# A change to a kernel

A Trainium2 kernel in raw Bass. Each change is traced through the code before it is run; then its result is given, and at the end why.

## The inputs

From the reference program:

~~~python
kernel_name = 'mk_prb_d1_jaxref_r4_4aa810'
~~~

The reference program's inputs, by name, type and shape:

~~~text
L0_attn_hidden_states: float32 [4, 1024, 512]
L0_attn_Wq: float32 [512, 2048]
L0_attn_bq: float32 [2048]
L0_attn_Wcmp: float32 [512, 1]
L0_attn_bcmp: float32 [1]
L0_attn_Wk: float32 [512, 128]
L0_attn_bk: float32 [128]
L0_attn_Wv: float32 [512, 128]
L0_attn_bv: float32 [128]
L0_attn_Wlk: float32 [512, 2048]
L0_attn_blk: float32 [2048]
L0_attn_Wlv: float32 [512, 2048]
L0_attn_blv: float32 [2048]
L0_attn_qn_w: float32 [128]
L0_attn_kn_w: float32 [128]
L0_attn_Wo: float32 [2048, 512]
L0_attn_bo: float32 [512]
L0_ffn_input2: float32 [512, 512]
L0_ffn_scale: float32 []
L0_ffn_scale1: float32 []
~~~

## The kernel

This version passes the check below. Parts that the changes do not touch are left out, as marked.

~~~python
from contextlib import ExitStack
import concourse.bass as bass
from concourse import mybir
F32 = mybir.dt.float32
F32R = mybir.dt.float32r
BF16 = mybir.dt.bfloat16
F8 = mybir.dt.float8e4
ALU = mybir.AluOpType
ACT = mybir.ActivationFunctionType
NB, SEQ, HID, NH, D = 4, 1024, 512, 16, 128
NT = SEQ // 128
KT = HID // 128
# ... lines 13 to 18 stand in the diff
RMS_EPS = 128 * 1e-6
# ... lines 20 to 33 stand in the diff
    "d_a0 d_a1 d_a2 d_a3 d_a4 d_a5 d_a6 d_a7 d_o0 d_o1 d_o2 d_o3 d_o4 d_o5 d_o6 d_o7"
).split()
def units_of(u):
    return [u] if u % 8 == 0 else [u - 1, u] if u % 2 == 0 else [u, u - 1]
def width(u):
    return 32 * (u % 8 + 1)
def nloc(u):
    return 128 if u % 8 == 0 else 256
# ... lines 42 to 47 left out
def tile_base(t):
    return t - AHEAD if t < 8 else 14 + 6 * (t - 8) if t < 16 else 64 * (t // 8 - 1) + 9 + 7 * (t % 8)
LAGS = {"stats": (0, 0, 0), "power": (0, 0, 0), "norm": (1, 1, 1), "turn": (2, 2, 3), "hi": (2, 2, 3), "lo": (2, 2, 3),
        "max": (2, 2, 3), "ew": (3, 3, 4), "wm": (3, 3, 4), "et": (3, 4, 8), "park": (3, 3, 4)}
BLOCK_LAGS = {"kv": (4, 5, 7), "put": (4, 5, 7), "rope": (5, 5, 7), "turn": (6, 7, 9), "hi": (6, 7, 9), "lo": (6, 7, 9)}
def tile_at(s, stage):
    for t in range(NTT):
        early = 2 if stage == "et" and t >= 8 and t % 8 == 7 else 0
        if tile_base(t) + LAGS[stage][min(t // 4, 2)] - early == s:
            return t
    return None
def block_at(s, stage):
    for k in range(NTT // 4):
        late = 2 if k >= 2 and k % 2 == 0 else 0
        if tile_base(4 * k + 3) + BLOCK_LAGS[stage][min(k, 2)] + late == s:
# ... lines 63 to 70 stand in the diff
def ffn_at(s, lag):
    for t in range(NTT):
        if ffn_base(t) + lag == s:
            return t
    return None
def weight_chunks():
    out = [("w", 0, c, c - AHEAD) for c in range(6)]
# ... lines 78 to 84 left out
CHUNKS = weight_chunks()
# ... lines 86 to 93 left out
def build(nc, x, Wq, bq, Wcmp, bcmp, Wk, bk, Wv, bv, Wlk, blk, Wlv, blv, qnw, knw, Wo, bo,
# ... lines 95 to 100 left out
    with ctx:
        S = {name: ctx.enter_context(nc.semaphore("s_" + name)) for name in SIGNALS}
        xh = sb("xh", [128, NT, KT, 128], F32R)
        xl = sb("xl", [128, NT, KT, 128], F32R)
        xsh = sb("xsh", [128, KT, 128], F32R)
        xsl = sb("xsl", [128, KT, 128], F32R)
        ini = sb("ini", [128, 2, 512])
        wr = sb("wr", [128, 2, 512])
        wh = sb("wh", [128, 2, KT, 768], F32R)
        wl = sb("wl", [128, 2, KT, 768], F32R)
        woh = sb("woh", [128, 2, 512], F32R)
        wol = sb("wol", [128, 2, 512], F32R)
        acc = sb("acc", [128, NT, 512])
# ... lines 114 to 119 left out
        tA = sb("tA", [128, 2, NT, 64])
        tB = sb("tB", [128, 2, NT, 64])
        cA = sb("cA", [128, 2, 64])
        cB = sb("cB", [128, 2, 64])
        wqk = sb("wqk", [128, 64])
        P = sb("P", [128, 2, 2, 512])
# ... lines 126 to 140 left out
        a8 = sb("a8", [128, 4, 512], F8)
        b8 = sb("b8", [128, 4, 512], F8)
# ... lines 143 to 145 left out
        w2q = sb("w2q", [128, KT, 512], BF16)
        et = sb("et", [128, KT, 128])
        wkv = sb("wkv", [128, KT, 256])
# ... lines 149 to 151 left out
        wcb = sb("wcb", [128, 512])
        bob = sb("bob", [128, 512])
        br = sb("br", [128, 2, 2, 2, 128])
        cst = sb("cst", [128, C_N])
        minus1 = sb("minus1", [128, 128])
        junk = sb("junk", [128, 128], BF16)
# ... lines 158 to 165 stand in the diff
        eg = sb("eg", [128, 2, 128])
        wm = sb("wm", [128, 32])
        sm = sb("sm", [128, 16])
        smt = sb("smt", [128, 2, 12])
        st = sb("st", [128, 2, 12])
        mh = sb("mh", [128, 4])
# ... lines 172 to 179 left out
        isc = sb("isc", [128, 5])
        bcm = sb("bcm", [128, 1])
        wrow = P[:, 1, 0, 0:256]
# ... lines 183 to 185 left out
        bS2 = ctx.enter_context(nc.psum_tensor("bS", [128, 2, 512], F32))
# ... lines 187 to 195 left out
            return ap.bitcast(F32)
        def rows(t):
            return acc[:, t, :] if t < 8 else ini[:, t % 2, :]
        def rows_loaded(e, t):
            if t < 8:
                e.wait_ge(S["d_a%d" % t], 16)
# ... lines 202 to 208 stand in the diff
            p = 2 - u % 2
            return w[:, :, 0:p + 1:p, :]
        def logits_of(t):
            return (bY if t >= FIRST_TILES else bS[1])[:, 0:128]
        def out_of(u):
            return bQK if u == NU - 1 else bY
# ... lines 215 to 230 left out
        def weights_there(e, gi, parts):
            if gi < NG:
                e.wait_ge(S["split"], w_index(gi, parts[-1]) + 1)
            else:
                e.wait_ge(S["d_%s%d" % ("q" if parts[0] == 0 else "v", gi % 2)], 32 * len(parts) * (gi // 2 - 3))
        def wo_there(e, gi):
            if gi < NG:
                e.wait_ge(S["wolo"], o_index(gi, 1) + 1)
            else:
                e.wait_ge(S["d_h"], 64 * (gi - NG + 1))
        def run_sync(e):
            def load_chunk(q):
                kind, gi, c, _ = CHUNKS[q]
# ... lines 244 to 251 left out
                if kind == "o":
# ... lines 253 to 267 left out
            def keep_wo(gi, c):
                e.wait_ge(S["wolo"], o_index(gi, c) + 1)
                e.dma_start(kepto[gi, c, 0], f32(woh[:, c, :])).then_inc(S["d_ko"], 16)
                e.dma_start(kepto[gi, c, 1], f32(wol[:, c, :])).then_inc(S["d_ko"], 16)
            def fetch_w(gi, c):
# ... lines 273 to 277 left out
                landed = S["d_%s%d" % ("q" if c < 4 else "v", gi % 2)]
                for n, half in enumerate(w_halves(gi, c)):
                    e.dma_start(f32(half), kept_of(gi % NG, c, n)).then_inc(landed, 16)
            def fetch_wo(gi):
                e.wait_ge(S["wo"], 8 * gi)
                e.wait_ge(S["d_ko"], 16 * 4 * NG)
                for c in range(2):
                    e.dma_start(f32(woh[:, c, :]), kepto[gi % NG, c, 0]).then_inc(S["d_h"], 16)
                    e.dma_start(f32(wol[:, c, :]), kepto[gi % NG, c, 1]).then_inc(S["d_h"], 16)
            def load_bias(gi):
                g = gi % NG
                if gi >= 2:
                    e.wait_ge(S["raw"], 8 * (gi - 1))
                for j, w in enumerate((bq, blk)):
                    for h in range(2):
                        o = g * 256 + h * 128
                        src = w[o:o + 128].rearrange("(a d) -> a d", a=1).broadcast_to([128, 128])
# ... lines 295 to 314 stand in the diff
                e.wait_ge(S["init"], ffn_pos(t) + 1)
                e.dma_start(inis[t], ini[:, t % 2, :]).then_inc(S["d_is"], 16)
            def park_x(t):
                e.wait_ge(S["lo_x"], t + 1)
                e.dma_start(xs[t, 0], pair(f32(xsh[:, :, :]))).then_inc(S["d_xs"], 16)
                e.dma_start(xs[t, 1], pair(f32(xsl[:, :, :]))).then_inc(S["d_xs"], 16)
            def fetch_x(t):
                u = t // 8 * 64 - 8 + t % 8
                e.wait_ge(S["qk"], u + 1)
                e.wait_ge(S["v"], u + 1)
                e.wait_ge(S["d_xs"], 32 * (t - 7))
                e.dma_start(pair(f32(xh[:, t % 8])), xs[t, 0]).then_inc(S["d_r%d" % (t % 8)], 16)
                e.dma_start(pair(f32(xl[:, t % 8])), xs[t, 1]).then_inc(S["d_r%d" % (t % 8)], 16)
            def store(u):
# ... lines 329 to 337 stand in the diff
                for n, w in enumerate((a8, b8)):
# ... lines 339 to 359 stand in the diff
            load_acc(2)
            load_chunk(0)
            load_chunk(1)
            load_acc(3)
            load_acc(4)
            e.dma_start(wkv[:, :, 0:128], Wk.rearrange("(k p) n -> p k n", p=128)).then_inc(S["d_kv"], 16)
            e.dma_start(wkv[:, :, 128:256], Wv.rearrange("(k p) n -> p k n", p=128)).then_inc(S["d_kv"], 16)
            e.dma_start(bkv[:, 0:128], bk.rearrange("(a n) -> a n", a=1)).then_inc(S["d_kv"], 16)
            e.dma_start(bkv[:, 128:256], bv.rearrange("(a n) -> a n", a=1)).then_inc(S["d_kv"], 16)
# ... lines 369 to 373 left out
            e.dma_start(wrow[:, 0:128], bc(qnw, 128)).then_inc(S["d_t"], 16)
            e.dma_start(wrow[:, 128:256], bc(knw, 128)).then_inc(S["d_t"], 16)
            e.dma_start(tA[:, 1], tabs[0]).then_inc(S["d_t"], 16)
            e.dma_start(tB[:, 1], tabs[1]).then_inc(S["d_t"], 16)
            e.dma_start(cA[:, :, :], ctabs[0]).then_inc(S["d_t"], 16)
            e.dma_start(cB[:, :, :], ctabs[1]).then_inc(S["d_t"], 16)
            load_chunk(4)
            load_chunk(5)
            load_bias(0)
            e.dma_start(bob[:, :], bc(bo, 512)).then_inc(S["d_3"], 16)
            e.dma_start(blT[:, :], blv.rearrange("(h d) -> d h", d=128),
                        allow_slow_non_contiguous=True).then_inc(S["d_3"], 16)
            qnext = 6
# ... lines 387 to 394 stand in the diff
                    park_x(tile_at(s, "park"))
                if u6 is not None and (u6 // 8) % 8 == 7 and s < NU:
                    store(u6)
                if u8 is not None and (u8 // 8) % 8 == 7 and u8 + 8 < NU:
                    load_acc(u8 // 64 * 8 + 8 + u8 % 8)
# ... lines 400 to 404 left out
                for kind, gi, c, split_at in CHUNKS:
                    if kind == "w" and max(split_at, 0) + 2 == s:
                        keep(gi, c)
                    if kind == "o" and split_at + 2 == s:
                        keep_wo(gi, c)
                if s >= 56 and s % 8 < 6 and s // 8 + 1 < NU // 8:
                    fetch_w(s // 8 + 1, s % 8)
                if s % 8 == 6 and 0 < s // 8 + 1 < NU // 8:
                    load_bias(s // 8 + 1)
# ... lines 414 to 426 stand in the diff
                    load_ini(t)
            for u in range(NU - 7, NU):
# ... lines 429 to 435 stand in the diff
                if u < 8:
                    e.wait_ge(S["lo_x"], u + 1)
                elif u // 8 % NG == 0:
                    e.wait_ge(S["d_r%d" % (u % 8)], 32 * (u // 64))
            def proj_qk(u, half):
# ... lines 441 to 447 left out
                for kt in (0, 1) if half == 0 else (2, 3):
                    a, al = xh[:, i, kt, :], xl[:, i, kt, :]
                    b, bl = wh[:, w, kt, 0:512], wl[:, w, kt, 0:512]
                    e.matmul(bQK[:, :], a, b, start=kt == 0, stop=False)
                    e.matmul(bQK[:, :], a, bl, start=False, stop=False)
                    last = e.matmul(bQK[:, :], al, b, start=False, stop=kt == 3)
                if half == 1:
                    last.then_inc(S["qk"], 1)
            def proj_v(u):
# ... lines 457 to 462 left out
                for kt in range(KT):
                    a, al = xh[:, i, kt, :], xl[:, i, kt, :]
                    b, bl = wh[:, w, kt, 512:768], wl[:, w, kt, 512:768]
                    e.matmul(bVC[:, 0:256], a, b, start=kt == 0, stop=False)
                    e.matmul(bVC[:, 0:256], a, bl, start=False, stop=False)
                    last = e.matmul(bVC[:, 0:256], al, b, start=False, stop=kt == KT - 1)
# ... lines 469 to 477 left out
            def scores(u, h):
                b, i, C = u // 64, u % 8, width(u)
                if h == 0:
                    e.wait_ge(S["lo_qk"], u + 1)
                    if u == 0:
                        e.wait_ge(S["eg"], FIRST_TILES)
                    if b == 0 and i % 4 == 0:
                        e.wait_ge(S["lo_ck"], i // 4 + 1)
# ... lines 486 to 496 left out
            def turn_p(u):
                nb = u % 8 // 4 + 1
                for h in range(2):
# ... lines 500 to 509 left out
                    for n in range(nb):
# ... lines 511 to 535 left out
            def out_proj(u, h):
# ... lines 537 to 549 left out
                if h == 1:
                    last.then_inc(S["wo"], 1)
                    free["Y"] = ("acc", u + 1)
            def turn_x(t):
                e.wait_ge(S["xn"], t + 1)
                if free["T"]:
                    e.wait_ge(S[free["T"][0]], free["T"][1])
                for kt in range(KT):
                    last = e.transpose(bT[:, kt * 128:(kt + 1) * 128], xt[:, t % XR, kt * 128:(kt + 1) * 128], ident)
                last.then_inc(S["xt"], 1)
                free["T"] = ("lo_x", t + 1)
            def logits(t):
                e.wait_ge(S["dg"], t + 1)
                if t >= FIRST_TILES:
                    e.wait_ge(S[free["Y"][0]], free["Y"][1])
                    free["Y"] = ("eg", t + 1)
                elif t:
                    e.wait_ge(S["eg"], t)
                e.matmul(logits_of(t), minus1[:, :], dg[:, :], start=True, stop=True).then_inc(S["bc"], 1)
            def entries(t):
                e.wait_ge(S["wm"], t + 1)
# ... lines 571 to 573 left out
                for kt in range(KT):
                    last = e.matmul(entries_of(t)[:, kt * 32:(kt + 1) * 32], xt[:, t % XR, kt * 128:(kt + 1) * 128], wm[:, :],
                                    start=True, stop=True)
                last.then_inc(S["et"], 1)
                free[bank] = ("put_et", t + 1)
            def entries_ffn(t, f):
                e.wait_ge(S["wm"], t + 1)
                e.wait_ge(S[free["T"][0]], free["T"][1])
                e.wait_ge(S["q8"], 4 + ffn_pos(f) + 1)
                e.wait_ge(S[free["Y"][0]], free["Y"][1])
                for kt in range(KT):
                    c = slice(kt * 128, (kt + 1) * 128)
                    m = e.matmul(entries_of(t)[:, kt * 32:(kt + 1) * 32], xt[:, t % XR, c], wm[:, :], start=True, stop=True)
                    if kt == KT - 1:
                        m.then_inc(S["et"], 1)
                    last = e.matmul(bY[:, :], q8[:, ffn_pos(f) % QR, c], w2q[:, kt, :], start=kt == 0, stop=kt == KT - 1)
                last.then_inc(S["ff"], 1)
                free["T"] = ("put_et", t + 1)
                free["Y"] = ("init", ffn_pos(f) + 1)
            def ckv(k):
                e.wait_ge(S["put_et"], 4 * k + 4)
                e.wait_ge(S[free["Y"][0]], free["Y"][1])
                if k == 0:
                    e.wait_ge(S["d_kv"], 16 * 4)
                    e.wait_ge(S["nb"], 1)
                for kt in range(KT):
                    e.matmul(bY[:, 0:256], et[:, kt, :], wkv[:, kt, :], start=kt == 0, stop=False)
                e.matmul(bY[:, 0:256], minus1[0:1, :], bkv[:, :], start=False, stop=True).then_inc(S["kv"], 1)
                free["Y"] = ("lo_cv", k + 1)
            def turn_ck(k):
                e.wait_ge(S["cks"], k + 1)
                e.wait_ge(S[free["T"][0]], free["T"][1])
                e.transpose(bT[:, 0:128], ckr[:, 0:128], ident).then_inc(S["ct"], 1)
                free["T"] = ("lo_ck", k + 1)
            def ffn(t):
                e.wait_ge(S["q8"], 4 + ffn_pos(t) + 1)
                e.wait_ge(S[free["Y"][0]], free["Y"][1])
                for kt in range(KT):
                    last = e.matmul(bY[:, :], q8[:, ffn_pos(t) % QR, kt * 128:(kt + 1) * 128], w2q[:, kt, :],
                                    start=kt == 0, stop=kt == KT - 1)
                last.then_inc(S["ff"], 1)
                free["Y"] = ("init", ffn_pos(t) + 1)
            e.wait_ge(S["d_c"], 16)
            for s in range(FIRST, 0):
# ... lines 618 to 620 left out
                if tile_at(s, "et") is not None:
                    entries(tile_at(s, "et"))
                if block_at(s, "kv") is not None:
                    ckv(block_at(s, "kv"))
            for s in range(NU):
# ... lines 626 to 628 left out
                if block_at(s, "turn") is not None:
                    turn_ck(block_at(s, "turn"))
# ... lines 631 to 635 left out
                if block_at(s, "kv") is not None:
                    ckv(block_at(s, "kv"))
                if tile_at(s, "et") is not None and ffn_at(s, 3) is not None:
                    entries_ffn(tile_at(s, "et"), ffn_at(s, 3))
                elif tile_at(s, "et") is not None:
                    entries(tile_at(s, "et"))
                elif ffn_at(s, 3) is not None:
                    ffn(ffn_at(s, 3))
# ... lines 644 to 687 left out
        def run_scalar(e):
# ... lines 689 to 701 left out
            def hi_p(u):
                nb = u % 8 // 4 + 1
# ... lines 704 to 706 left out
                e.activation(flat(pch[:, 0:nb]), bP[1][:, 0:nb * 256], ACT.Copy).then_inc(S["hi_p"], 1)
# ... lines 708 to 744 left out
            def hi_c(u):
# ... lines 746 to 748 left out
                if u == 0:
                    e.wait_ge(S["bl"], 1)
# ... lines 751 to 754 left out
            def hi_wo(q):
                gi, c = CHUNKS[q][1:3]
                e.wait_ge(S["d_w%d" % (q % 2)], 16 * LANDED[q])
                if gi >= 1:
                    e.wait_ge(S["wo"], 8 * gi)
                    e.wait_ge(S["d_ko"], 64 * gi)
                e.activation(woh[:, c, :], wr[:, q % 2, :], ACT.Copy).then_inc(S["wohi"], 1)
            def hi_x(t):
                e.wait_ge(S["xt"], t + 1)
                if t >= 9:
                    e.wait_ge(S["d_xs"], 32 * (t - 8))
# ... lines 766 to 775 stand in the diff
                e.activation(b8[:, slot8(t), :], bT[:, :], ACT.Copy, scale=isc[:, 2:3],
                             saturate=False).then_inc(S["b8"], 1)
            def cast_w2(kt):
                e.wait_ge(S["d_u%d" % (kt % 3)], 16 * (kt // 3 + 1))
# ... lines 780 to 786 stand in the diff
                e.wait_ge(S["wl"], t + 1)
                if t == 0:
                    e.wait_ge(S["d_c"], 16)
                if t >= 1:
                    e.wait_ge(S["bc"], t)
                e.activation(dg[:, :], ident, ACT.Copy, scale=smt[:, t % 2, 2:3]).then_inc(S["dg"], 1)
            def exp_w(t):
                e.wait_ge(S["eg"], t + 1)
                if t >= 2:
                    e.wait_ge(S["wm"], t - 1)
                e.activation(eg[:, t % 2, :], eg[:, t % 2, :], ACT.Exp, scale=-1.0, bias=smt[:, t % 2, 3:4], accum_out=smt[:, t % 2, 4:5])
                e.activation(smt[:, t % 2, 5:6], smt[:, t % 2, 2:3], ACT.Exp, bias=smt[:, t % 2, 3:4]).then_inc(S["ew"], 1)
            def put_et(t):
                e.wait_ge(S["et"], t + 1)
                if t >= 4:
                    e.wait_ge(S["kv"], t // 4)
                e.activation(et[:, :, (t % 4) * 32:(t % 4 + 1) * 32], entries_of(t).rearrange("p (k c) -> p k c", k=KT),
# ... lines 804 to 815 left out
            def hi_ck(k):
# ... lines 817 to 820 left out
                c = slice((k % 2) * 128, (k % 2 + 1) * 128)
                if b == 0:
                    dst = qkh[:, :, 3 + k % 2, :]
                    src = bT[:, 0:128].unsqueeze(1).broadcast_to([128, 2, 128])
# ... lines 825 to 827 left out
            e.dma_start(wcb[:, :], Wcmp.rearrange("n a -> a n").broadcast_to([128, 512])).then_inc(S["d_g"], 16)
            e.dma_start(bcm[:, :], bc(bcmp, 1)).then_inc(S["d_g"], 16)
            e.dma_start(isc[:, 0:1], bc(sc0, 1)).then_inc(S["d_s"], 16)
            e.dma_start(isc[:, 1:2], bc(sc1, 1)).then_inc(S["d_s"], 16)
            e.wait_ge(S["ones"], 1)
            e.activation(junk[:, 0:1], mh[:, 0:1], ACT.Exp)
            for s in range(FIRST, 0):
                if tile_at(s, "ew") is not None:
                    exp_w(tile_at(s, "ew"))
                if tile_at(s, "hi") is not None:
                    hi_x(tile_at(s, "hi"))
                    cast_x(tile_at(s, "hi"))
                if tile_at(s, "norm") is not None:
                    diagonal(tile_at(s, "norm"))
                if tile_at(s, "et") is not None:
                    put_et(tile_at(s, "et"))
                if block_at(s, "put") is not None:
                    put_kv(block_at(s, "put"))
            for s in range(NU):
# ... lines 847 to 849 left out
                if block_at(s, "hi") is not None:
                    hi_ck(block_at(s, "hi"))
                if tile_at(s, "hi") is not None:
                    hi_x(tile_at(s, "hi"))
                    cast_x(tile_at(s, "hi"))
                if block_at(s, "put") is not None:
                    put_kv(block_at(s, "put"))
                if tile_at(s, "et") is not None:
                    put_et(tile_at(s, "et"))
# ... lines 859 to 884 left out
                if s in W2_STEPS:
                    cast_w2(W2_STEPS.index(s))
# ... lines 887 to 911 left out
        def run_vector(e):
# ... lines 913 to 935 left out
            def neg_r(u):
                e.wait_ge(S["r4"], u + 1)
                e.tensor_scalar(ngr[:, u % 4], r4[:, u % 4, 0:4:2], -1.0, None, ALU.mult,
                                ALU.bypass).then_inc(S["ngr"], 1)
            def mask_cmp(u):
                d_ = bS2[:, :, 256 + width(u) - 32:256 + width(u)]
                e.wait_ge(S["s"], 2 * u + 2)
                e.tensor_tensor(d_, d_, cst[:, C_M32:C_M32 + 32].unsqueeze(1).broadcast_to([128, 2, 32]),
# ... lines 944 to 953 left out
            def neg_max(u):
# ... lines 955 to 960 left out
                else:
                    e.wait_ge(S["r4"], u + 1)
                    by, first, r = -1.0, ALU.mult, r4[:, u % 4, 0:4:2]
                e.scalar_tensor_tensor(out=nm[:, u % 4], in0=m, scalar=by, in1=r.unsqueeze(2).broadcast_to([128, 2, 2]),
                                       op0=first, op1=ALU.mult).then_inc(S["nm"], 1)
# ... lines 966 to 977 left out
            def sums(u):
                e.wait_ge(S["s8"], u + 1)
                e.wait_ge(S["el"], 2 * u + 2)
                e.tensor_scalar(rs[:, u % 4], su[:, u % 4], 1e-9, None, ALU.max, ALU.bypass).then_inc(S["rs0"], 1)
            def inverse(u):
                e.wait_ge(S["s8"], u + 1)
                e.wait_ge(S["el"], 2 * u + 2)
                if u % 8 == 0:
                    e.wait_ge(S["rs0"], u // 8 + 1)
# ... lines 987 to 994 left out
            def add_out(u):
                a = acc[:, u % 8, :]
                e.wait_ge(S["wo"], u + 1)
                if (u // 8) % 8 != 0:
                    e.wait_ge(S["acc"], u - 7)
                elif u < 64:
                    e.wait_ge(S["xn"], u + 1)
                else:
                    e.wait_ge(S["bo"], u // 64 * 8 + u % 8 - 7)
                e.tensor_tensor(a, out_of(u)[:, :], a, ALU.add).then_inc(S["acc"], 1)
# ... lines 1005 to 1008 left out
            def norm_stats(t):
                rows_loaded(e, t)
                if t >= 2:
                    e.wait_ge(S["xn"], t - 1)
                e.bn_stats(st[:, t % 2, 0:6], rows(t)).then_inc(S["bs"], 1)
                e.wait_ge(S["bs"], t + 1)
                e.bn_aggr(st[:, t % 2, 6:8], st[:, t % 2, 0:6]).then_inc(S["ba"], 1)
                e.wait_ge(S["ba"], t + 1)
                e.tensor_scalar(st[:, t % 2, 8:9], st[:, t % 2, 7:8], 1e-5, None, ALU.add, ALU.bypass).then_inc(S["xv"], 1)
            def normalise(t):
                xs = xt[:, t % XR, :]
# ... lines 1020 to 1026 stand in the diff
                if t >= 2:
                    e.wait_ge(S["ew"], t - 1)
                e.tensor_tensor_reduce(junkd[:, :], xs, wcb[:, :], 1.0, bcm[:, 0:1], ALU.mult, ALU.add,
                                       smt[:, t % 2, 2:3]).then_inc(S["wl"], 1)
            def lo_x(t):
                hi, lo = (xh[:, t], xl[:, t]) if t < 8 else (xsh[:, :, :], xsl[:, :, :])
                e.wait_ge(S["b8"], t + 1)
                if t >= 9:
                    e.wait_ge(S["d_xs"], 32 * (t - 8))
                e.tensor_tensor(pair(lo), bT[:, :], f32(pair(hi)), ALU.subtract).then_inc(S["lo_x"], 1)
            def group_max(t):
                e.wait_ge(S["bc"], t + 1)
                if t >= 2:
                    e.wait_ge(S["ew"], t - 1)
                e.tensor_tensor_reduce(eg[:, t % 2, :], logits_of(t), cst[:, C_MG:C_MG + 128], 1.0, -GONE, ALU.add, ALU.min,
                                       smt[:, t % 2, 3:4]).then_inc(S["eg"], 1)
            def excess(n):
                if n < KT:
                    e.wait_ge(S["c8"], n + 1)
# ... lines 1046 to 1056 stand in the diff
                e.tensor_scalar(qb[:, :], b, 120.0, -120.0, ALU.min, ALU.max).then_inc(S["qb"], 1)
                e.wait_ge(S["qb"], n + 1)
                e.tensor_tensor(qb[:, :], b, qb[:, :], ALU.subtract).then_inc(S["qd"], 1)
            def rejoin(n):
                dst = w2q[:, n, :] if n < KT else q8[:, (n - KT) % QR, :]
                e.wait_ge(S["qd"], n + 1)
                if n >= KT + QR:
                    e.wait_ge(S["ff"], n - KT - QR + 1)
                e.scalar_tensor_tensor(out=dst, in0=qb[:, :], scalar=2.0, in1=qa[:, :], op0=ALU.mult,
                                       op1=ALU.add).then_inc(S["qs"], 1)
            def weights4(t):
                e.wait_ge(S["ew"], t + 1)
                e.reciprocal(smt[:, t % 2, 10:11], smt[:, t % 2, 4:5]).then_inc(S["re"], 1)
                e.wait_ge(S["re"], t + 1)
                if t >= 1:
                    e.wait_ge(S["et"], t)
                e.tensor_scalar(wm[:, :], cst[:, C_SEL:C_SEL + 32], smt[:, t % 2, 10:11], smt[:, t % 2, 5:6], ALU.mult,
                                ALU.mult).then_inc(S["wm"], 1)
# ... lines 1075 to 1081 stand in the diff
                e.scalar_tensor_tensor(out=a, in0=bY[:, :], scalar=isc[:, 4:5], in1=a, op0=ALU.mult,
                                       op1=ALU.add).then_inc(S["init"], 1)
            def lo_p(u):
                n = (u % 8 // 4 + 1) * 256
                e.wait_ge(S["hi_p"], u + 1)
                nb = u % 8 // 4 + 1
                e.tensor_tensor(flat(pcl[:, 0:nb]), bP[1][:, 0:n], f32(flat(pch[:, 0:nb])),
                                ALU.subtract).then_inc(S["lo_p"], 1)
            def lo_cv(k):
                b = k // 2
                e.wait_ge(S["css"], k + 1)
                e.tensor_tensor(cvl[:, b % 2, k % 2, :], bY[:, 128:256], f32(cvh[:, b % 2, k % 2, :]),
                                ALU.subtract).then_inc(S["lo_cv"], 1)
            def rope_ck(k):
# ... lines 1096 to 1102 stand in the diff
                e.tensor_tensor(ckr[:, 64:128], ckr[:, 64:128], wqk[:, :], ALU.mult).then_inc(S["crest"], 1)
                e.wait_ge(S["cm"], k + 1)
                e.tensor_tensor(ckr[:, 0:64], ct[:, 0, :], ct[:, 1, :], ALU.add).then_inc(S["cadd"], 1)
                e.wait_ge(S["ckp"], k + 1)
                e.wait_ge(S["cadd"], k + 1)
                e.wait_ge(S["crest"], k + 1)
                e.tensor_scalar(ckr[:, 0:128], ckr[:, 0:128], sm[:, 14:15], None, ALU.mult,
                                ALU.bypass).then_inc(S["cks"], 1)
            def lo_ck(k):
                e.wait_ge(S["hi_ck"], k + 1)
                if k < 2:
                    lo, hi = qkl[:, :, 3 + k, :], qkh[:, :, 3 + k, :]
                    src = bT[:, 0:128].unsqueeze(1).broadcast_to([128, 2, 128])
                else:
                    c = slice((k % 2) * 128, (k % 2 + 1) * 128)
                    lo, hi, src = ckl[:, c], ckh[:, c], bT[:, 0:128]
                e.tensor_tensor(lo, src, f32(hi), ALU.subtract).then_inc(S["lo_ck"], 1)
            for s in range(FIRST, 0):
                if tile_at(s, "stats") is not None:
                    norm_stats(tile_at(s, "stats"))
                if s == FIRST + 1:
                    e.wait_ge(S["d_s"], 16 * 2)
                    e.tensor_scalar(isc[:, 2:4], isc[:, 0:2], 0.5, None, ALU.mult, ALU.bypass)
                    e.reciprocal(sm[:, 14:16], isc[:, 0:2]).then_inc(S["rsc"], 1)
                    e.wait_ge(S["rsc"], 1)
                    e.tensor_tensor(isc[:, 4:5], sm[:, 14:15], sm[:, 15:16], ALU.mult).then_inc(S["isc"], 1)
                if s == FIRST + 1:
                    e.wait_ge(S["d_g"], 16 * 2)
                if s == FIRST + 2:
                    e.wait_ge(S["d_c"], 16)
# ... lines 1133 to 1138 stand in the diff
                    normalise(tile_at(s, "norm"))
                if tile_at(s, "max") is not None:
                    group_max(tile_at(s, "max"))
# ... lines 1142 to 1149 stand in the diff
                    lo_ck(block_at(s, "lo"))
                if u2 is not None:
                    mask_max(u2, 0)
                    mask_cmp(u2)
                    max8(u2, 0)
                    mask_max(u2, 1)
# ... lines 1156 to 1162 left out
                if ffn_at(s, 3) is not None:
                    init(ffn_at(s, 3))
                if block_at(s, "put") is not None:
                    lo_cv(block_at(s, "put"))
# ... lines 1167 to 1194 left out
                if tile_at(s, "wm") is not None:
                    weights4(tile_at(s, "wm"))
                if block_at(s, "rope") is not None:
                    rope_ck(block_at(s, "rope"))
# ... lines 1199 to 1204 left out
                if ffn_at(s, 0) is not None:
                    excess(KT + ffn_pos(ffn_at(s, 0)))
                if ffn_at(s, 1) is not None:
                    rejoin(KT + ffn_pos(ffn_at(s, 1)))
                if s - 1 in W2_STEPS:
                    excess(W2_STEPS.index(s - 1))
                    rejoin(W2_STEPS.index(s - 1))
                if s == 0:
                    e.wait_ge(S["d_3"], 32)
                    e.tensor_scalar(blT[:, :], blT[:, :], 0.5, None, ALU.mult, ALU.bypass).then_inc(S["bl"], 1)
# ... lines 1215 to 1242 left out
        def run_gpsimd(e):
# ... lines 1244 to 1253 left out
            def power_ck(k):
                e.wait_ge(S["cke"], k + 1)
                e.tensor_tensor(sm[:, 14:15], sm[:, 13:14], mh[:, 0:1], ALU.pow).then_inc(S["ckp"], 1)
            def rope_rest(u):
                kr = raw[:, u % 2, :, 1, 64:128]
                e.wait_ge(S["sq"], u + 1)
                e.tensor_tensor(kr, kr, wqk[:, :].unsqueeze(1).broadcast_to([128, 2, 64]),
                                ALU.mult).then_inc(S["krest"], 1)
# ... lines 1262 to 1268 left out
            def normalise_p(u, h):
# ... lines 1270 to 1276 left out
                    e.wait_ge(S["rs"], u + 1)
                    e.wait_ge(S["sub"], u + 1)
                e.tensor_scalar(pl, pl, rs[:, u % 4, h, 1:2], 0.5, ALU.mult, ALU.mult)
                e.tensor_scalar(pc, pc, rs[:, u % 4, h, 0:1], 0.5, ALU.mult, ALU.mult).then_inc(S["norm"], 1)
            def rope_b(u):
                e.wait_ge(S["raw"], u + 1)
# ... lines 1283 to 1289 stand in the diff
                                           tB[:, :, u % 8, d_].unsqueeze(1).broadcast_to([128, 2, 2, 32]), ALU.mult)
                last.then_inc(S["t2"], 1)
                e.tensor_tensor(t1[:, :, :, :], raw[:, u % 2, :, :, 0:64],
                                tA[:, :, u % 8, :].unsqueeze(1).broadcast_to([128, 2, 2, 64]), ALU.mult).then_inc(S["t1"], 1)
            def split(q):
                _, gi, c, _ = CHUNKS[q]
# ... lines 1296 to 1302 left out
                e.tensor_scalar(h_, src, 1.0, 1.0, ALU.mult, ALU.mult).then_inc(S["sh"], 1)
                e.wait_ge(S["sh"], w_index(gi, c) + 1)
                e.tensor_tensor(l_, src, f32(h_), ALU.subtract).then_inc(S["split"], 1)
            def add_bo(t):
                a = acc[:, t % 8, :]
                if t < 8:
                    e.wait_ge(S["acc"], 56 + t + 1)
                    e.wait_ge(S["d_3"], 32)
                else:
                    e.wait_ge(S["d_a%d" % (t % 8)], 16 * (t // 8 + 1))
                e.tensor_tensor(a, a, bob[:, :], ALU.add).then_inc(S["bo0" if t < 8 else "bo"], 1)
            def quant_nan(n):
                dst = w2q[:, n, :] if n < KT else q8[:, (n - KT) % QR, :]
# ... lines 1316 to 1318 left out
                e.tensor_scalar(qn[:, :], dst, BIG / 450.0, 0.0, ALU.mult, ALU.mult).then_inc(S["qn"], 1)
                e.wait_ge(S["qn"], n + 1)
                e.tensor_tensor(dst, dst, qn[:, :], ALU.add).then_inc(S["q8"], 1)
            def new_ck(b, n):
                e.wait_ge(S["lo_ck"], 2 * b + n + 1)
                e.wait_ge(S["s"], 2 * (64 * b - 1) + 2)
                for dst, src in ((qkh, ckh), (qkl, ckl)):
# ... lines 1326 to 1351 stand in the diff
            e.wait_ge(S["ones"], 1)
            for s in range(FIRST, LAST):
                u0, u2 = unit_at(s, 0), unit_at(s, 2)
                if u2 is not None and u2 % 64 == 63 and u2 + 1 < NU:
                    new_ck(u2 // 64 + 1, 0)
                if u0 is not None:
# ... lines 1358 to 1361 left out
                if ffn_at(s, 2) is not None:
                    quant_nan(KT + ffn_pos(ffn_at(s, 2)))
                if s - 2 in W2_STEPS:
                    quant_nan(W2_STEPS.index(s - 2))
                if block_at(s, "rope") is not None:
                    power_ck(block_at(s, "rope"))
                if s < 0 and tile_at(s, "power") is not None:
                    power_x(tile_at(s, "power"))
                if s < 0:
# ... lines 1371 to 1376 stand in the diff
                    power_qk(u0)
                if u2 is not None:
                    keep_8(u2)
                    normalise_p(u2, 0)
                    normalise_p(u2, 1)
                if s >= 0 and tile_at(s, "power") is not None:
# ... lines 1383 to 1389 left out
                if s >= 64 and s // 64 < NB and 3 <= s % 64 < 11:
# ... lines 1391 to 1428 left out
def kernel(**inputs):
# ... lines 1430 to 1438 left out
    for name, v in given.items():
# ... lines 1440 to 1442 left out
        args.append(nc.dram_tensor("in_" + name, a.shape, mybir.dt.from_np(a.dtype), kind="ExternalInput").ap())
    out = nc.dram_tensor("out_0", (NB, SEQ, HID), F32, kind="ExternalOutput").ap()
# ... lines 1445 to 1447 left out
~~~

## The check

Each version is built for the chip and then run in the instruction-level simulator with its race detector on. The run must end, and the outputs must be finite and agree with the reference within bounds. A version can fail by a data race, a semaphore race, a deadlock, NaN or inf, wrong values, a read of memory that it has not written, or a refusal by the build. The simulator fills memory that was never written with NaN and refuses most reads of bytes that still belong to an earlier tile.

## Change 1, to the kernel above

~~~diff
--- before.py
+++ after.py
@@ -13,6 +13,7 @@
 NG = NH // 2
 NU = NB * NG * NT
 NTT = NB * NT
+NL = 16
 NEG = -1e30
 GONE = -3e38
 BIG = 3.4e38
@@ -20,14 +21,14 @@
 SQD = float(D) ** 0.5
 XR, QR = 4, 2
 C_ID, C_MK, C_MG, C_SEL, C_M32, C_N = 0, 128, 512, 640, 672, 704
-AHEAD = 9
+AHEAD = 8
 FIRST_TILES = 7
 FIRST, LAST = -AHEAD, NU + 6
 SIGNALS = (
     "tr qk v s ptl ptc c wo xt bc et kv ct ff "
     "kscale hi_qk pl hi_p lo_p lo_cv sq el es put_v hi_c wohi hi_x b8 ew put_et css hi_ck c8 "
     "lo_qk rs raw t1 krest add ngr mc m8 ttr mr nm lo_c acc wolo bs ba xv xn wl dg lo_x "
-    "eg re wm init nb cke cm crest cadd cks lo_ck bl rsc isc wk tab rs0 "
+    "eg re wm init nb cke cm crest cadd cks lo_ck bl rsc isc wk tab ctab rs0 "
     "r4 rstd ckp norm t2 sh split bo bo0 ones newck e8 s8 sub sqs qb qd qs qn q8 "
     "d_c d_s d_g d_3 d_t d_kv d_w0 d_w1 d_k0 d_k1 d_ko d_q0 d_q1 d_v0 d_v1 d_h d_f d_e0 d_e1 d_e2 d_e3 d_80 d_81 d_82 d_b0 d_b1 d_xs d_i0 d_i1 d_is d_u0 d_u1 d_u2 "
     "d_r0 d_r1 d_r2 d_r3 d_r4 d_r5 d_r6 d_r7 "
@@ -63,8 +64,8 @@
             return k
     return None
 def ffn_base(t):
-    return 64 * (NB - 1) + 6 + 7 * t if t < 8 else tile_base(t) + 5
-W2_STEPS = (5, 8, 10, 13)
+    return 64 * (NB - 1) + 2 + 7 * t // 2 if t < NL else tile_base(t) + 5
+W2_STEPS = (66, 68, 70, 72)
 FFN_ORDER = sorted(range(NTT), key=ffn_base)
 def ffn_pos(t):
     return FFN_ORDER.index(t)
@@ -158,8 +159,8 @@
         xs = nc.dram_tensor("xs", (NTT, 2, 128, 512), F32, kind="Internal").ap()
         kept = nc.dram_tensor("kept", (NG, 6, 2, 128, 512), F32, kind="Internal").ap()
         kepto = nc.dram_tensor("kepto", (NG, 2, 2, 128, 512), F32, kind="Internal").ap()
-        part = nc.dram_tensor("part", (NT, 128, 512), F32, kind="Internal").ap()
-        eights = nc.dram_tensor("eights", (NT, 2, 128, 512), F8, kind="Internal").ap()
+        part = nc.dram_tensor("part", (NL, 128, 512), F32, kind="Internal").ap()
+        eights = nc.dram_tensor("eights", (NL, 2, 128, 512), F8, kind="Internal").ap()
         inis = nc.dram_tensor("inis", (NTT, 128, 512), F32, kind="Internal").ap()
         junkd = sb("junkd", [128, 512], BF16)
         dg = sb("dg", [128, 128])
@@ -202,7 +203,7 @@
             else:
                 e.wait_ge(S["d_i%d" % (t % 2)], 16 * ((t - 8) // 2 + 1))
         def slot8(t):
-            return t % 4 if t < 8 else 3
+            return t % 4 if t < NL else 3
         def bc(ap, n):
             return ap.rearrange("(a n) -> a n", a=1).broadcast_to([128, n])
         def qk_of(w, u):
@@ -295,20 +296,23 @@
                         e.dma_start(br[:, gi % 2, h, j, :], src).then_inc(S["d_b%d" % (gi % 2)], 16)
             def load_acc(t):
                 i = t % 8
-                if t < 8:
-                    e.dma_start(acc[:, i, :], x[0, i * 128:(i + 1) * 128, :]).then_inc(S["d_a%d" % i], 16)
+                if t >= 8:
+                    e.wait_ge(S["d_o%d" % i], 16 * (t // 8))
+                if t < NL:
+                    e.dma_start(acc[:, i, :], x[t // 8, i * 128:(i + 1) * 128, :]).then_inc(S["d_a%d" % i], 16)
                     return
-                e.wait_ge(S["d_is"], 16 * (t - 7))
-                e.wait_ge(S["d_o%d" % i], 16 * (t // 8))
+                e.wait_ge(S["d_is"], 16 * (t - NL + 1))
                 e.dma_start(acc[:, i, :], inis[t]).then_inc(S["d_a%d" % i], 16)
             def load_w2(kt):
-                e.wait_ge(S["et"], kt % 3 + 6)
+                e.wait_ge(S["et"], kt % 3 + NL - 2)
                 if kt >= 3:
                     e.wait_ge(S["c8"], kt - 2)
                 e.dma_start(xt[:, kt % 3 + 1, :], W2[kt * 128:(kt + 1) * 128, :]).then_inc(S["d_u%d" % (kt % 3)], 16)
             def load_ini(t):
-                if t >= 10:
-                    e.wait_ge(S["d_is"], 16 * (t - 9))
+                if 10 <= t < NL + 2:
+                    e.wait_ge(S["xn"], t - 1)
+                if t >= NL + 2:
+                    e.wait_ge(S["d_is"], 16 * (t - NL - 1))
                 e.dma_start(ini[:, t % 2, :], x[t // 8, (t % 8) * 128:(t % 8 + 1) * 128, :]).then_inc(
                     S["d_i%d" % (t % 2)], 16)
             def park_ini(t):
@@ -329,9 +333,11 @@
                 b, i = u // 64, u % 8
                 if b == 0:
                     e.wait_ge(S["bo0"], i + 1)
-                    e.dma_start(part[i], acc[:, i, :]).then_inc(S["d_o%d" % i], 16)
+                else:
+                    e.wait_ge(S["acc"], u + 1)
+                if b < NL // 8:
+                    e.dma_start(part[8 * b + i], acc[:, i, :]).then_inc(S["d_o%d" % i], 16)
                     return
-                e.wait_ge(S["acc"], u + 1)
                 e.dma_start(out[b, i * 128:(i + 1) * 128, :], acc[:, i, :]).then_inc(S["d_o%d" % i], 16)
             def park_eights(t):
                 e.wait_ge(S["b8"], t + 1)
@@ -339,21 +345,21 @@
                     e.dma_start(eights[t, n], w[:, t % 4, :]).then_inc(S["d_e%d" % (t % 4)], 16)
             def fetch_eights(t):
                 if t < 3:
-                    e.wait_ge(S["d_e%d" % t], 64)
+                    e.wait_ge(S["d_e%d" % t], 8 * NL)
                 else:
                     e.wait_ge(S["qd"], KT + ffn_pos(t - 3) + 1)
                 for n, w in enumerate((a8, b8)):
                     e.dma_start(w[:, t % 3, :], eights[t, n]).then_inc(S["d_8%d" % (t % 3)], 16)
             def fetch_part(t):
-                e.wait_ge(S["d_o%d" % t], 16)
+                e.wait_ge(S["d_o%d" % (t % 8)], 16 * (t // 8 + 1))
                 if t < 2:
-                    e.wait_ge(S["d_is"], 16 * (NTT - 8))
+                    e.wait_ge(S["d_is"], 16 * (NTT - NL - 1 + t))
                 else:
                     e.wait_ge(S["d_f"], 16 * (t - 1))
                 e.dma_start(ini[:, t % 2, :], part[t]).then_inc(S["d_i%d" % (t % 2)], 16)
             def store_whole(t):
                 e.wait_ge(S["init"], ffn_pos(t) + 1)
-                e.dma_start(out[0, t * 128:(t + 1) * 128, :], ini[:, t % 2, :]).then_inc(S["d_f"], 16)
+                e.dma_start(out[t // 8, t % 8 * 128:(t % 8 + 1) * 128, :], ini[:, t % 2, :]).then_inc(S["d_f"], 16)
             load_acc(0)
             load_acc(1)
             e.dma_start(cst[:, :], consts).then_inc(S["d_c"], 16)
@@ -387,8 +393,8 @@
             for s in range(FIRST, LAST):
                 u6, u2 = unit_at(s, 7), unit_at(s, 2)
                 u8 = unit_at(s, 9)
-                if tile_at(s, "hi") is not None and tile_at(s, "hi") < 8:
-                    park_eights(tile_at(s, "hi"))
+                if tile_at(s - 1, "hi") is not None and tile_at(s - 1, "hi") < NL:
+                    park_eights(tile_at(s - 1, "hi"))
                 if 64 <= s < NU and s % 8 == 5:
                     fetch_wo(s // 8)
                 if tile_at(s, "park") is not None and tile_at(s, "park") >= 8:
@@ -414,13 +420,13 @@
                 if s + 2 in W2_STEPS:
                     load_w2(W2_STEPS.index(s + 2))
                 t = ffn_at(s, 5)
-                if t is not None and t >= 8:
+                if t is not None and t >= NL:
                     park_ini(t)
-                if t is not None and t < 8:
+                if t is not None and t < NL:
                     store_whole(t)
-                if ffn_at(s, -2) is not None and ffn_at(s, -2) < 8:
+                if ffn_at(s, -2) is not None and ffn_at(s, -2) < NL:
                     fetch_eights(ffn_at(s, -2))
-                if ffn_at(s, 1) is not None and ffn_at(s, 1) < 8:
+                if ffn_at(s, 1) is not None and ffn_at(s, 1) < NL:
                     fetch_part(ffn_at(s, 1))
                 t = tile_at(s + 1, "stats")
                 if t is not None and t >= 8:
@@ -429,7 +435,7 @@
                 store(u)
             for i in range(NT):
                 e.wait_ge(S["d_o%d" % i], 16 * NB)
-            e.wait_ge(S["d_f"], 16 * NT)
+            e.wait_ge(S["d_f"], 16 * NL)
         def run_tensor(e):
             free = {"T": None, "Y": None, "V": None}
             def x_there(u):
@@ -766,10 +772,10 @@
                 dst = xh[:, t] if t < 8 else xsh[:, :, :]
                 e.activation(pair(dst), bT[:, :], ACT.Copy).then_inc(S["hi_x"], 1)
             def cast_x(t):
-                if 4 <= t < 8:
-                    e.wait_ge(S["d_e%d" % (t % 4)], 32)
-                if t >= 8:
-                    e.wait_ge(S["qd"], KT + (ffn_pos(t - 1) + 1 if t > 8 else 0))
+                if 4 <= t < NL:
+                    e.wait_ge(S["d_e%d" % (t % 4)], 32 * (t // 4))
+                if t >= NL:
+                    e.wait_ge(S["qd"], KT + (ffn_pos(t - 1) + 1 if t > NL else 0))
                 if t == 0:
                     e.wait_ge(S["isc"], 1)
                 e.activation(a8[:, slot8(t), :], bT[:, :], ACT.Copy, scale=isc[:, 0:1], saturate=False)
@@ -780,7 +786,7 @@
                 if kt:
                     e.wait_ge(S["qd"], kt)
                 else:
-                    e.wait_ge(S["d_e3"], 64)
+                    e.wait_ge(S["d_e3"], 8 * NL)
                 e.activation(a8[:, 3, :], xt[:, kt % 3 + 1, :], ACT.Copy, scale=isc[:, 1:2], saturate=False)
                 e.activation(b8[:, 3, :], xt[:, kt % 3 + 1, :], ACT.Copy, scale=isc[:, 3:4], saturate=False).then_inc(S["c8"], 1)
             def diagonal(t):
@@ -1020,7 +1026,7 @@
                 e.wait_ge(S["rstd"], t + 1)
                 if t >= XR:
                     e.wait_ge(S["et"], t - XR + 1)
-                if 9 <= t < 12:
+                if NL + 1 <= t < NL + 4:
                     e.wait_ge(S["c8"], KT)
                 e.tensor_scalar(xs, rows(t), st[:, t % 2, 6:7], st[:, t % 2, 9:10], ALU.subtract, ALU.mult).then_inc(S["xn"], 1)
                 e.wait_ge(S["xn"], t + 1)
@@ -1046,11 +1052,11 @@
                     a, b = a8[:, 3, :], b8[:, 3, :]
                 else:
                     t = FFN_ORDER[n - KT]
-                    if t < 8:
+                    if t < NL:
                         e.wait_ge(S["d_8%d" % (t % 3)], 32 * (t // 3 + 1))
                     else:
                         e.wait_ge(S["b8"], t + 1)
-                    a, b = a8[:, t % 3 if t < 8 else 3, :], b8[:, t % 3 if t < 8 else 3, :]
+                    a, b = a8[:, t % 3 if t < NL else 3, :], b8[:, t % 3 if t < NL else 3, :]
                 if n:
                     e.wait_ge(S["qs"], n)
                 e.tensor_scalar(qa[:, :], a, 240.0, -240.0, ALU.min, ALU.max)
@@ -1075,7 +1081,7 @@
             def init(t):
                 a = ini[:, t % 2, :]
                 e.wait_ge(S["ff"], ffn_pos(t) + 1)
-                if t < 8:
+                if t < NL:
                     e.wait_ge(S["d_i%d" % (t % 2)], 16 * (t // 2 + NTT // 2 - 3))
                 else:
                     e.wait_ge(S["xn"], t + 1)
@@ -1096,7 +1102,7 @@
                 e.wait_ge(S["css"], k + 1)
                 e.tensor_scalar(sm[:, 13:14], sm[:, 12:13], RMS_EPS, None, ALU.add, ALU.bypass).then_inc(S["cke"], 1)
                 if k == 0:
-                    e.wait_ge(S["tab"], 1)
+                    e.wait_ge(S["ctab"], 1)
                 e.tensor_tensor(ct[:, 0, :], ckr[:, 0:64], cA[:, k % 2, :], ALU.mult)
                 e.tensor_tensor(ct[:, 1, 0:32], ckr[:, 32:64], cB[:, k % 2, 0:32], ALU.mult)
                 e.tensor_tensor(ct[:, 1, 32:64], ckr[:, 0:32], cB[:, k % 2, 32:64], ALU.mult).then_inc(S["cm"], 1)
@@ -1133,6 +1139,8 @@
                 if s == FIRST + 4:
                     e.wait_ge(S["d_kv"], 16 * 4)
                     e.tensor_scalar(bkv[:, :], bkv[:, :], -1.0, None, ALU.mult, ALU.bypass).then_inc(S["nb"], 1)
+                if block_at(s, "rope") is not None:
+                    rope_ck(block_at(s, "rope"))
                 if tile_at(s, "wm") is not None:
                     weights4(tile_at(s, "wm"))
                 if tile_at(s, "norm") is not None:
@@ -1142,8 +1150,6 @@
                     lo_x(tile_at(s, "lo"))
                 if block_at(s, "put") is not None:
                     lo_cv(block_at(s, "put"))
-                if block_at(s, "rope") is not None:
-                    rope_ck(block_at(s, "rope"))
             for s in range(NU):
                 u0, u1, u2, u3, u4, u5 = (unit_at(s, lag) for lag in range(6))
                 if block_at(s, "lo") is not None:
@@ -1283,7 +1289,7 @@
                 if u >= 1:
                     e.wait_ge(S["add"], u)
                 else:
-                    e.wait_ge(S["tab"], 1)
+                    e.wait_ge(S["tab"], 4)
                 for k in range(2):
                     d_, s_ = slice(32 * k, 32 * k + 32), slice(32 - 32 * k, 64 - 32 * k)
                     last = e.tensor_tensor(t2[:, :, :, d_], raw[:, u % 2, :, :, s_],
@@ -1326,26 +1332,28 @@
                     s_ = f32(src[:, n * 128:(n + 1) * 128]).unsqueeze(1).broadcast_to([128, 2, 128])
                     last = e.tensor_copy(dst[:, :, 3 + n, :], s_)
                 last.then_inc(S["newck"], 1)
+            def tables_ck():
+                e.wait_ge(S["d_t"], 16 * 6)
+                w = wrow[:, 128:256]
+                e.tensor_scalar(w, w, SQD, 1.0, ALU.mult, ALU.mult).then_inc(S["wk"], 1)
+                e.wait_ge(S["wk"], 1)
+                e.tensor_tensor(cA[:, :, :], cA[:, :, :], w[:, 0:64].unsqueeze(1).broadcast_to([128, 2, 64]), ALU.mult)
+                for k in range(2):
+                    d_, s_ = slice(32 * k, 32 * k + 32), slice(32 - 32 * k, 64 - 32 * k)
+                    e.tensor_tensor(cB[:, :, d_], cB[:, :, d_], w[:, s_].unsqueeze(1).broadcast_to([128, 2, 32]),
+                                    ALU.mult)
+                e.tensor_tensor(wqk[:, :], wrow[:, 64:128], wrow[:, 192:256], ALU.mult).then_inc(S["ctab"], 1)
             def tables():
                 b8_ = [128, NT, 64]
-                e.wait_ge(S["d_t"], 16 * 6)
                 for j in range(2):
                     w = wrow[:, j * 128:(j + 1) * 128]
                     if j:
-                        e.tensor_scalar(w, w, SQD, 1.0, ALU.mult, ALU.mult).then_inc(S["wk"], 1)
                         e.wait_ge(S["wk"], 1)
                     e.tensor_tensor(tA[:, j], tA[:, 1], w[:, 0:64].unsqueeze(1).broadcast_to(b8_), ALU.mult)
                     for k in range(2):
                         d_, s_ = slice(32 * k, 32 * k + 32), slice(32 - 32 * k, 64 - 32 * k)
                         e.tensor_tensor(tB[:, j, :, d_], tB[:, 1, :, d_],
-                                        w[:, s_].unsqueeze(1).broadcast_to([128, NT, 32]), ALU.mult)
-                w = wrow[:, 128:256]
-                e.tensor_tensor(cA[:, :, :], cA[:, :, :], w[:, 0:64].unsqueeze(1).broadcast_to([128, 2, 64]), ALU.mult)
-                for k in range(2):
-                    d_, s_ = slice(32 * k, 32 * k + 32), slice(32 - 32 * k, 64 - 32 * k)
-                    e.tensor_tensor(cB[:, :, d_], cB[:, :, d_], w[:, s_].unsqueeze(1).broadcast_to([128, 2, 32]),
-                                    ALU.mult)
-                e.tensor_tensor(wqk[:, :], wrow[:, 64:128], wrow[:, 192:256], ALU.mult).then_inc(S["tab"], 1)
+                                        w[:, s_].unsqueeze(1).broadcast_to([128, NT, 32]), ALU.mult).then_inc(S["tab"], 1)
             e.memset(minus1[:, :], -1.0)
             e.memset(sq[:, :, 128:129], RMS_EPS)
             e.memset(mh[:, :], -0.5).then_inc(S["ones"], 1)
@@ -1371,6 +1379,8 @@
                     for q, c in enumerate(CHUNKS):
                         if c[0] == "w" and c[3] == s:
                             split(q)
+                if s == -3:
+                    tables_ck()
                 if s == -2:
                     tables()
                 if u0 is not None:
~~~

### Trace

1. The diff, hunk by hunk.
- `NL = 16` added; `AHEAD` 9 to 8, so `FIRST = -8` and `tile_base(t) = t - 8` for t < 8; semaphore `ctab` added.
- `ffn_base` for t < 16 becomes `194 + 7*t//2`; `W2_STEPS` becomes (66, 68, 70, 72).
- DRAM `part` and `eights` grow to 16 tiles; `slot8` is `t % 4` up to t = 15.
- `load_acc`, `load_w2`, `load_ini`: new counts on `d_is`, `et`, `xn`.
- `store`, `fetch_eights`, `fetch_part`, `store_whole`: batches 0 and 1 go through `part`; counts on `d_e`, `d_is`, `d_o`.
- `park_eights` is issued one step later; final wait `d_f >= 16*NL`.
- `cast_x`, `cast_w2`, `normalise`, `excess`, `init`: thresholds 8 become NL.
- `rope_ck` waits on `ctab` and moves ahead of `weights4` in the negative steps; `rope_b` waits `tab >= 4`.
- `tables_ck` split out of `tables`, called at s = -3; `tab` incremented on the four `tB` writes.

2. The schedule in numbers. tile_base: t = 0..7 gives -8..-1; 8..15 gives 14..56; 16..23 gives 73, 80, ..., 122; 24..31 gives 137, 144, ..., 186. `ffn_base` for t ≥ 16 is 78..127, then 142..191. For t < 16 it is 194, 197, 201, 204, 208, ..., 246. So FFN_ORDER is 16..31, then 0..15; `ffn_pos(t) = t - 16` for t ≥ 16 and `t + 16` below. `park_ini(t)` is issued at ffn_base + 5: t = 29 at 182, t = 30 at 189, t = 31 at 196.

3. `d_is` in `load_ini` and `load_acc`. Are two parks ever in flight at these waits? `load_ini(18)` is issued at s = 86 and waits `16 * (18 - 17) = 16`; park 16 was issued at 83, park 17 comes at 90. `load_ini(31)` at 185 waits 224, fourteen parks, with park 29 issued at 182 and park 30 at 189. Each wait equals all parks issued so far. `load_acc(16)` waits `d_is >= 16` at about s = 129, when parks 16..22 are issued; `load_ini(23)` earlier on the same queue waited for 96, which covers `inis[16]`. These waits hold.

4. `d_is` in `fetch_part`. `fetch_part(0)` is issued at s = 195 and waits `16 * (32 - 16 - 1 + 0) = 240`, fifteen parks (16..30). Fifteen are issued by then, and park 30 is the last reader of `ini[:, 0]`. `fetch_part(1)` at s = 198 waits 256, after park 31 at 196. The old constant was the full total 16·24, because the old base 198 put both fetches after park 31. The Trainium skill, DMA: Bandwidth & Descriptors, warns that two DMAs in flight on one semaphore can fill each other's count. 240 is the sum of all issued, so only full completion meets it. Does park 31's increment follow the wait for 240? It is issued later on the same sync queue, behind that wait. Closed by the issue order behind `e.wait_ge(S["d_is"], ...)`.

5. `d_f`. `store_whole(t)` is issued at ffn_base + 5: 199, 202, 206, 209, 213. `fetch_part(t)` at ffn_base + 1: 195, 198, 202, 205, 209, 212. At s = 202 the loop body calls `store_whole(1)` before `fetch_part(2)`: the lines `t = ffn_at(s, 5)` ... `store_whole(t)` stand above `fetch_part(ffn_at(s, 1))`. `fetch_part(2)` then waits `16 * (t - 1) = 16` on `d_f`, and two DMAs that increment `d_f` have been issued, `store_whole(0)` at 199 and `store_whole(1)` just before. In the passing version the spacing was 7: stores at 203, 210, fetch of t = 2 at 213 with the same wait of 16.

6. That comparison changes step 5's weight. In the passing version `store_whole(1)` at 210 also preceded `fetch_part(2)` at 213 with a wait for 16, and nothing on `d_f` separated stores 0 and 1. Old `store_whole(1)` waited `init(1)`, which waited `d_i1` from `fetch_part(1)`, which waited only on `d_o1` and `d_is`. So the pattern is old for t = 2. It is still tested on its own terms. `fetch_part(2)` overwrites `ini[:, 0]`, which `store_whole(0)` reads. A count of 16 can be made of parts of both stores; the same page states that HWDGE completion is not FIFO per issuing engine. The code does not order the two stores, and the printed lines show no other wait. The hazard exists for even t = 2, 4, ..., 14 (s = 209: `store_whole(3)`, then `fetch_part(4)` waiting 48 with four issued). For odd t, `fetch_part(3)` at 205 waits 32 with two issued, which is exact. The check accepted the same overlap in the passing version, so this is not a new fault, though it is not closed by a line.

7. `d_i` in `init(t)`: `16 * (t // 2 + 13)`. `load_ini` for t = 8..31 gives 12 loads per parity, then `fetch_part` adds one each; t = 0 waits 208, t = 15 waits 320 = 12 + 8 loads. Exact. `load_ini(10)` waits `xn >= 9`, tile 8 normalised, the last reader of `ini[:, 0]`; `bn_stats` precedes it through `rstd`.

8. `a8`/`b8`. Each park adds 32 to `d_e[t % 4]`; four parks give 128 = `8 * NL`, matching `fetch_eights` and `cast_w2(0)`. `cast_x(12)` waits 96, parks 0, 4, 8. Park 15: hi at 59, park at 60, `cast_w2(0)` at 66. `cast_x(16)` at 76 waits `qd >= 4`, given at s = 73. `fetch_eights(t)` is issued at base − 2: t = 3 at 202 waits `excess` of tile 0 at 194; slots 0..2 stay apart from slot 3.

9. `xt` for W2. `load_w2(0)` at s = 64 waits `et >= 14`: tile 13 owns slot 1, et at 57. kt = 2 waits 16, tile 15, et at 56 + 8 − 2 = 62. kt = 3 at 70 waits `c8 >= 1`. `normalise(16)` uses slot 0; 17..19 wait `c8 >= 4`. Consistent.

10. `acc` and `part`. `load_acc(8+i)` waits `d_o >= 16`, `add_bo` follows by `d_a`. `store` for batch 1 is issued at s = 127..134; `fetch_part(8)` waits `d_o0 >= 32` at s = 223, when two stores plus batch 2's (s = 191) are issued. Batch 2's store followed `load_acc(16)`, which waited for 32, so the count is unambiguous.

11. Tables. `wrow` aliases `P[:, 1, 0, 0:256]`; its last readers are now the `tB` writes, counted by `tab >= 4`. `rope_ck(0)` waits `ctab`, but that increment sits only on the `wqk` write. The `cA` and `cB` writes precede it on GpSimd, each core on its own partitions, the same arrangement as the old single `tab`. `tA[:, 1]` is written in place at j = 1 after the j = 0 read on the same partitions, and before the final increments. Block 0: tile_base(3) = −5, kv and put at −1, rope at 0, so the moved negative-step call never fires. `rope_rest` reads `wqk`; `rope_b(0)`, just before it on GpSimd, waits `tab >= 4`, and those increments come after the `wqk` write. Block 1: base −1, kv 4, rope 4 + ... `BLOCK_LAGS` put 5, rope 5, both at s = 4, unchanged relative spacing.

12. Dense tail. With spacing 3 or 4, lags 0..3 of consecutive tiles meet: at s = 197 `init(0)` precedes `excess` of tile 1 on VectorE; `qs`, `ff` and QR = 2 waits are indexed by position and hold. The waits inside `quant_nan` and the tensor loop around s = −8..0 with the shifted `AHEAD` are partly left out.

13. Weighing. No printed count fails. The riskiest new access is `fetch_part(0)` into `ini[:, 0]`, closed by `d_is >= 240`; the `d_f` overlap of step 6 is inherited. The shifted start remains the largest unseen risk. The forecast is a pass.

Verdict before the run: it passes the check (chance of passing: 62 in 100).

### Result

The version failed with a semaphore race.

~~~text
SemaphoreRace: SP (I-1414) waits for semaphore $209 s_d_f >= 16, which can be met by SP (I-1390) (incremented it to 16) and also by SP (I-1408) (incremented it to 32): on hardware the wait may pass after either.
~~~

## Trying a fix

Steps 5 and 6 found it: `fetch_part(2)` waits `d_f >= 16` with two stores issued, likely I-1390 (`store_whole(0)`) and I-1408 (`store_whole(1)`). `ffn_base` set the spacing. The wait must count every issued store: t for even t, t - 1 for odd.

~~~diff
--- before.py
+++ after.py
@@ -356,5 +356,5 @@
                     e.wait_ge(S["d_is"], 16 * (NTT - NL - 1 + t))
                 else:
-                    e.wait_ge(S["d_f"], 16 * (t - 1))
+                    e.wait_ge(S["d_f"], 32 * (t // 2))
                 e.dma_start(ini[:, t % 2, :], part[t]).then_inc(S["d_i%d" % (t % 2)], 16)
             def store_whole(t):
~~~

`fetch_part(t)` now counts exactly the stores issued before it: `store_whole(t - 1)` precedes an even fetch in the same step and follows an odd one. Every later increment is issued behind the wait. The store waited for needs only earlier fetches, so no cycle arises. The main risk is a second fault hidden by this one, such as a `d_is` wait in `load_acc` or a fault in the dense tail. Chance of passing: 70 in 100.

The patched version passed the check.

The run confirms that a wait counting every issued store removes the message; the patched version was not run on a chip. It cures the fault with more order than needed: an even `fetch_part(t)` now also waits for `store_whole(t - 1)`, which reads the other `ini` slot, and that overlap is given up. One semaphore per slot, in `store_whole` and `fetch_part`, would keep it. No part of change 1 is undone.

## Why change 1 failed

The wait of `fetch_part(2)` for `d_f >= 16` is meant for store 0, but store 1 adds to the same semaphore before that wait, and nothing completes store 0 first. Two DMAs in flight on one semaphore can fill each other's count (the Trainium skill, DMA: Bandwidth & Descriptors). Before, `fetch_part(1)` (206) followed store 0 (203), and store 1 waited through `init(1)` for that fetch. A semaphore write lands after its engine's earlier writes, so store 0 was complete before store 1 was issued. An increment that a wait does not count is safe when it is ordered after those that the wait counted. Now `fetch_part(1)` (198) precedes store 0 (199). On a chip the wait could pass early; whether `ini[:, 0]` is then overwritten unread is not settled (not run).

The trace in hindsight. Steps 5 and 6 found the exact wait, then dismissed it: "The check accepted the same overlap in the passing version, so this is not a new fault". The overlap was assumed identical without comparing where the other DMAs fell. Step 6 followed old store 1 to `init(1)` and `fetch_part(1)` but looked only at that fetch's waits, not at its place on the queue, although step 5 lists the new order. Step 6 admitted the hazard was "not closed by a line", and step 13 still passed it over as inherited; its "No printed count fails" is false. An open wait with two feeders should have decided the forecast. Step 9 also miscounts: tile 13 has base 44 and `et` lag 8, so step 52, not 57; its wait still holds. Step 3's "Each wait equals all parks issued so far" is false as well: `load_ini(24)` at 136 waits 112, seven parks, when park 23 at 132 has made eight. The patched version keeps these lines and passed.

To carry over. When a change tightens the spacing of steps whose DMAs share one semaphore, list the DMAs issued before each wait, and where the count is below their total, find what ordered them in the old schedule and check that this order survives.
